# A change to a kernel

A Trainium2 kernel in Tile. Each change is traced through the code before it is run; then its result is given, and at the end why.

## The kernel

This version passes the check below.

~~~python
from contextlib import ExitStack, contextmanager
import numpy as np
import concourse.bass as bass
import concourse.tile as tile
from concourse import mybir
from concourse.masks import make_identity
from concourse._compat import with_exitstack
F32 = mybir.dt.float32
F32R = mybir.dt.float32r
BF16 = mybir.dt.bfloat16
AF = mybir.ActivationFunctionType
ALU = mybir.AluOpType
AX = mybir.AxisListType
PSUM = bass.MemoryType.PSUM
DRAM = bass.MemoryType.DRAM
P = 128
T = 512
C = 256
H = 16
HD = 16
L = 32
E = 16
S = 64
F = 512
NS = E * S
NB = T // P
EPS = 1e-5
SCALE = L ** -0.5
NEG = -1.0e30
OFF = (0, 512, 1024, 896)
VW = HD + 1
class Bufs:
    def __init__(self, pool, **bufs):
        self.pool, self.bufs = pool, bufs
    def tile(self, shape, dt=F32, tag=None, name=None):
        return self.pool.tile(shape, dt, tag=tag, name=name or tag, bufs=self.bufs.get(tag, 1))
def merge(streams):
    live = []
    for span, steps in streams:
        steps = list(steps)
        if steps:
            live.append([span[0], (span[1] - span[0]) / len(steps), steps])
    while live:
        s = min(live, key=lambda v: v[0])
        s[2].pop(0)()
        s[0] += s[1]
        if not s[2]:
            live.remove(s)
@with_exitstack
def tile_block(ctx: ExitStack, tc: tile.TileContext, a, out):
    nc = tc.nc
    x_in = a["x"]
    B = x_in.shape[0]
    psum = {}
    @contextmanager
    def psum_banks(**bufs):
        with tc.tile_pool(name="pp", bufs=1, space=PSUM) as pp:
            psum["pool"] = Bufs(pp, **bufs)
            yield
    def ps1(shape, name, tag="m"):
        return psum["pool"].tile(shape, F32, tag=tag, name=name)
    @contextmanager
    def sbuf(name, side=None, **bufs):
        with tc.tile_pool(name=name, bufs=1, side=side) as p:
            yield Bufs(p, **bufs)
    def enter(cm):
        return ctx.enter_context(cm)
    def split(hi, lo, src, lo_eng=None):
        nc.scalar.copy(hi, src)
        (lo_eng or nc.vector).tensor_tensor(lo, src, hi.bitcast(F32), ALU.subtract)
    def mm3(ps, a_hl, b_hl, first, last):
        (ah, al), (bh, bl) = a_hl, b_hl
        nc.tensor.matmul(ps, ah, bh, start=first, stop=False)
        nc.tensor.matmul(ps, ah, bl, start=False, stop=False)
        nc.tensor.matmul(ps, al, bh, start=False, stop=last)
    dp = Bufs(enter(tc.tile_pool(name="dp", bufs=1, space=DRAM)), qk_d=4)
    cp = enter(sbuf("cp"))
    ident = cp.tile([P, P], F32, "ident")
    make_identity(nc, ident)
    neghalf = cp.tile([P, 8], F32, "neghalf")
    nc.gpsimd.memset(neghalf, -0.5)
    bg_c = cp.tile([P, E * 4], F32, "bg_c")
    bu_c = cp.tile([P, E * 4], F32, "bu_c")
    def layernorm_stats(pool, src, n, tag):
        mv = pool.tile([P, n, 2], F32, tag + "mv")
        for i in range(n):
            st = pool.tile([P, 6], F32, tag + "st")
            nc.vector.bn_stats(st, src[:, i, :])
            nc.vector.bn_aggr(mv[:, i, :], st)
        rs = pool.tile([P, n], F32, tag + "rs")
        nc.gpsimd.tensor_scalar(rs, mv[:, :, 1], EPS, None, ALU.add)
        nc.gpsimd.tensor_tensor(rs, rs, neghalf[:, :n], ALU.pow)
        return mv, rs
    def normalise(dst, src, n, mv, rs):
        for i in range(n):
            nc.vector.tensor_scalar(
                dst[:, i, :], src[:, i, :], mv[:, i, 0:1], rs[:, i : i + 1], ALU.subtract, ALU.mult
            )
    x1_d = [dp.tile([P, NB, C], F32, f"x1_{b}") for b in range(B)]
    ec_d = [dp.tile([P, 8, T], F32, f"ec_{b}") for b in range(B)]
    se_pool = tc.tile_pool(name="sp", bufs=1, side="right")
    sep = Bufs(se_pool.__enter__())
    se = [sep.tile([P, 2, NS], F32R, f"se{i}") for i in range(2)]
    g_b = sep.tile([P, C], F32, "g_b")
    b_b = sep.tile([P, C], F32, "b_b")
    att = ExitStack()
    ac = att.enter_context(sbuf("ac"))
    att.enter_context(psum_banks(m=3, s1=2, s2=2, pv=1))
    identb = ac.tile([P, P], BF16, "identb")
    make_identity(nc, identb)
    maskb = ac.tile([P, P], BF16, "maskb")
    nc.gpsimd.memset(maskb, 0.0)
    nc.gpsimd.affine_select(
        out=maskb, in_=maskb, pattern=[[-1, P]], compare_op=ALU.is_ge, fill=NEG, base=0, channel_multiplier=1
    )
    cosT = ac.tile([P, T], F32, "cosT")
    sinT = ac.tile([P, T], F32, "sinT")
    wq = [ac.tile([P, 2, 2 * C], F32R, f"wq{i}") for i in range(2)]
    wk = [ac.tile([P, 2, 2 * C], F32R, f"wk{i}") for i in range(2)]
    wv = [ac.tile([P, 2, C], F32R, f"wv{i}") for i in range(2)]
    wo = [ac.tile([P, 2, C], F32R, f"wo{i}") for i in range(2)]
    qb_c = ac.tile([P, 4], F32, "qb_c")
    kb_c = ac.tile([P, 4], F32, "kb_c")
    wqkb_c = ac.tile([P, 1], F32, "wqkb_c")
    M1 = ac.tile([P, P], F32, "M1")
    M2 = ac.tile([P, P], F32, "M2")
    JT = ac.tile([P, P], F32, "JT")
    bo_b = ac.tile([P, C], F32, "bo_b")
    with sbuf("setup") as sp:
        def small(src, shape, name):
            t = sp.tile(shape, F32, name)
            nc.sync.dma_start(t, src)
            return t
        cw = small(a["c_attn_w"].rearrange("(n p) c -> p n c", p=P), [P, 6, C], "cw")
        q2l = small(a["q2l_w"], [L, HD], "q2l")
        kv2l = small(a["kv2l_w"], [L, HD], "kv2l")
        l2o = small(a["l2o_w"], [HD, L], "l2o")
        bm16 = small(a["bm16"], [P, 8], "bm16")
        bm32 = small(a["bm32"], [P, 4], "bm32")
        wqk = small(a["wqk_w"], [L, L], "wqk")
        Jm = small(a["j"], [P, P], "Jm")
        nc.sync.dma_start(JT, a["jt"])
        nc.sync.dma_start(cosT, a["cos"])
        nc.sync.dma_start(sinT, a["sin"])
        cproj = small(a["cproj_w"].rearrange("(n p) c -> p n c", p=P), [P, 2, C], "cproj")
        cpb = small(a["cproj_b"].partition_broadcast(P), [P, C], "cpb")
        cb = sp.tile([P, 6], F32, "cb")
        nc.scalar.dma_start(cb, a["c_attn_b"].rearrange("(n p) -> p n", p=P), allow_slow_non_contiguous=True)
        def column(src, n, name, t=None):
            if t is None:
                t = sp.tile([P, 1], F32, name)
            for i in range(P // n):
                nc.scalar.dma_start(t[i * n : (i + 1) * n, :], src.rearrange("(p o) -> p o", o=1))
            return t
        q2lb_c = column(a["q2l_b"], L, "q2lb_c")
        kv2lb_c = column(a["kv2l_b"], L, "kv2lb_c")
        column(a["wqk_b"], L, "wqkb", wqkb_c)
        kvb = sp.tile([L, 1], F32, "kvb")
        nc.scalar.dma_start(kvb, a["kv2l_b"].rearrange("(p o) -> p o", o=1))
        l2ob = sp.tile([HD, 1], F32, "l2ob")
        nc.scalar.dma_start(l2ob, a["l2o_b"].rearrange("(p o) -> p o", o=1))
        def tiled(src, k, rep, n, name):
            t = sp.tile([k, rep, n], F32, name)
            nc.vector.tensor_copy(t, src.unsqueeze(1).to_broadcast([k, rep, n]))
            return t.rearrange("k r n -> k (r n)")
        def blockdiag(lhs, rhs, n, mask, dst):
            nh = mask.shape[1]
            pt = ps1([P, n], "bd_p")
            nc.tensor.matmul(pt, lhs, rhs, start=True, stop=True)
            rep = sp.tile([P, n], F32, f"{dst.tensor.name}_r")
            nc.vector.tensor_copy(rep, pt)
            nc.vector.tensor_tensor(
                dst.rearrange("p (h n) -> p h n", n=n),
                rep.unsqueeze(1).to_broadcast([P, nh, n]),
                mask.unsqueeze(2).to_broadcast([P, nh, n]),
                ALU.mult,
            )
            return dst
        i32 = ident[:L, :L]
        BDq = blockdiag(tiled(q2l, L, 8, HD, "q2l_t"), i32, L, bm16, sp.tile([P, C], F32, "BDq"))
        kv_t = tiled(kv2l, L, 8, HD, "kv_t")
        BDk = blockdiag(kv_t, i32, L, bm16, sp.tile([P, C], F32, "BDk"))
        for dst, BD, base, bcol, lb in ((wq, BDq, 0, qb_c, q2lb_c), (wk, BDk, 2, kb_c, kv2lb_c)):
            for cc in range(2):
                pt = ps1([P, 2 * C], "wp")
                for hf in range(2):
                    nc.tensor.matmul(
                        pt[:, hf * C : (hf + 1) * C],
                        cw[:, base + hf, cc * P : (cc + 1) * P],
                        BD,
                        start=True,
                        stop=True,
                    )
                split(dst[0][:, cc, :], dst[1][:, cc, :], pt)
            pt = ps1([P, 4], "wbp")
            for j in range(4):
                nc.tensor.matmul(
                    pt[:, j : j + 1],
                    BD[:, (j % 2) * P : (j % 2 + 1) * P],
                    cb[:, base + j // 2 : base + j // 2 + 1],
                    start=True,
                    stop=True,
                )
            nc.vector.tensor_scalar(bcol, pt, lb, None, ALU.add)
        pt = ps1([L, HD], "l2op")
        nc.tensor.transpose(pt, l2o, ident[:HD, :HD])
        l2oT = sp.tile([L, HD], F32, "l2oT")
        nc.vector.tensor_copy(l2oT, pt)
        BDg = blockdiag(kv_t, l2oT, HD, bm16, sp.tile([P, P], F32, "BDg"))
        for cc in range(2):
            pt = ps1([P, C], "wvp")
            for hf in range(2):
                nc.tensor.matmul(
                    pt[:, hf * P : (hf + 1) * P], cw[:, 4 + hf, cc * P : (cc + 1) * P], BDg, start=True, stop=True
                )
            split(wv[0][:, cc, :], wv[1][:, cc, :], pt)
        blockdiag(tiled(wqk, L, 4, L, "wqk_t"), i32, L, bm32, M1)
        pt = ps1([P, P], "m2p")
        nc.tensor.matmul(pt, Jm, M1, start=True, stop=True)
        nc.vector.tensor_copy(M2, pt)
        l2oT8 = tiled(l2oT, L, 8, HD, "l2oT8")
        i16 = tiled(ident[:HD, :HD], HD, 8, HD, "i16")
        pt = ps1([P, 2], "cvp")
        for hf in range(2):
            col = pt[:, hf : hf + 1]
            nc.tensor.matmul(col, BDg, cb[:, 4 + hf : 5 + hf], start=True, stop=False)
            nc.tensor.matmul(col, l2oT8, kvb, start=False, stop=False)
            nc.tensor.matmul(col, i16, l2ob, start=False, stop=True)
        cv = sp.tile([P, 2], F32, "cv")
        nc.vector.tensor_copy(cv, pt)
        woT = sp.tile([P, 2, C], F32, "woT")
        for cc in range(2):
            pt = ps1([P, C], "cpp")
            for n in range(2):
                nc.tensor.transpose(pt[:, n * P : (n + 1) * P], cproj[:, n, cc * P : (cc + 1) * P], ident)
            nc.vector.tensor_copy(woT[:, cc, :], pt)
            split(wo[0][:, cc, :], wo[1][:, cc, :], woT[:, cc, :])
        pt = ps1([P, C], "bop")
        for cc in range(2):
            nc.tensor.matmul(
                pt, cv[:, cc : cc + 1].to_broadcast([P, P]), woT[:, cc, :], start=(cc == 0), stop=(cc == 1)
            )
        nc.vector.tensor_tensor(bo_b, pt, cpb, ALU.add)
    ap = att.enter_context(
        sbuf("ap", xt=2, xT0=2, xT1=2, V=2, y=2, rc=2, rs=2, qkhl=3, Q3=3, mx=2, nm=2, nr=2, pr=3, rz=2, lnmv=2, lnst=2,
             lnrs=2)
    )
    k3s = []
    for i in range(3):
        k3 = ap.tile([98, 4, T], F32R, f"K3_{i}")
        nc.gpsimd.memset(k3[96:98].bitcast(F32), 1.0)
        k3s.append(k3)
    seq = {}
    stacks = {}
    def load(b):
        xt = ap.tile([P, NB, C], F32, "xt")
        nc.sync.dma_start(xt, x_in[b].rearrange("(n p) c -> p n c", p=P))
        seq[b] = {"xt": xt}
    def transposed(src, hl, cc):
        pt = ps1([P, T], "xtp")
        for n in range(NB):
            nc.tensor.transpose(pt[:, n * P : (n + 1) * P], src[:, n, cc * P : (cc + 1) * P], ident)
        split(hl[0][:, cc, :], hl[1][:, cc, :], pt)
    def prologue(b):
        s = seq[b]
        xt = s["xt"]
        s["xT"] = xT = [ap.tile([P, 2, T], F32R, f"xT{i}") for i in range(2)]
        yield lambda: transposed(xt, xT, 0)
        yield lambda: transposed(xt, xT, 1)
        s["V"] = V = ap.tile([P, NB, H, VW], F32, "V")
        s["y"] = ap.tile([P, NB, C], F32, "y")
        def values(n2):
            if n2 == 0:
                nc.gpsimd.tensor_tensor(xt, xt, bo_b.unsqueeze(1).to_broadcast([P, NB, C]), ALU.add)
                nc.gpsimd.memset(V[:, :, :, HD : HD + 1], 1.0)
            pt = ps1([P, 2, C], "vp")
            for i in range(2):
                n = n2 * 2 + i
                blk = slice(n * P, (n + 1) * P)
                for cc in range(2):
                    mm3(pt[:, i, :], [t[:, cc, blk] for t in xT], [t[:, cc, :] for t in wv], cc == 0, cc == 1)
            nc.scalar.copy(V[:, n2 * 2 : n2 * 2 + 2, :, :HD], pt.rearrange("p n (h d) -> p n h d", d=HD))
        yield lambda: values(0)
        yield lambda: values(1)
    def project(g):
        b, j = divmod(g, 4)
        xT = seq[b]["xT"]
        Q3 = ap.tile([98, 4, T], F32R, "Q3")
        K3 = k3s[g % len(k3s)]
        stacks[g] = Q3, K3
        for w, bcol in ((wq, qb_c), (wk, kb_c)):
            st = {}
            def latent(cc, w=w, bcol=bcol, st=st):
                if cc == 0:
                    st["pt"] = ps1([P, T], "qkp")
                pt = st["pt"]
                mm3(pt, [t[:, cc, j * P : (j + 1) * P] for t in w], [t[:, cc, :] for t in xT], cc == 0, cc == 1)
                if cc == 1:
                    st["c"] = ap.tile([P, T], F32, "rc")
                    st["s"] = ap.tile([P, T], F32, "rs")
                    nc.vector.scalar_tensor_tensor(st["s"], pt, bcol[:, j : j + 1], sinT, ALU.add, ALU.mult)
                    nc.vector.scalar_tensor_tensor(st["c"], pt, bcol[:, j : j + 1], cosT, ALU.add, ALU.mult)
            def rotate(w=w, st=st):
                pr = ps1([P, T], "ropep")
                o = ap.tile([P, 2, T], F32R, "qkhl")
                if w is wq:
                    nc.tensor.matmul(pr, M2, st["s"], start=True, stop=False)
                    nc.tensor.matmul(pr, M1, st["c"], start=False, stop=True)
                    nc.scalar.activation(o[:, 0, :], pr, AF.Identity, bias=wqkb_c)
                    nc.vector.scalar_tensor_tensor(
                        o[:, 1, :], pr, wqkb_c, o[:, 0, :].bitcast(F32), ALU.add, ALU.subtract
                    )
                else:
                    nc.tensor.matmul(pr, JT, st["s"], start=True, stop=True)
                    nc.vector.tensor_tensor(st["c"], pr, st["c"], ALU.add)
                    nc.scalar.copy(o[:, 0, :], st["c"])
                    nc.gpsimd.tensor_tensor(o[:, 1, :], st["c"], o[:, 0, :].bitcast(F32), ALU.subtract)
                d = dp.tile([2, L, 4, T], F32, "qk_d")
                for i in range(2):
                    nc.sync.dma_start(d[i].rearrange("l h t -> h l t"), o[:, i, :].bitcast(F32))
                both = d.rearrange("i l h t -> (i l) h t")
                if w is wq:
                    nc.sync.dma_start(Q3[0:64].bitcast(F32), both)
                    nc.sync.dma_start(Q3[64:96].bitcast(F32), d[0])
                else:
                    nc.sync.dma_start(K3[0:32].bitcast(F32), d[0])
                    nc.sync.dma_start(K3[32:96].bitcast(F32), both)
            yield lambda f=latent: f(0)
            yield lambda f=latent: f(1)
            yield rotate
    def pass1(g):
        Q3, K3 = stacks[g]
        mx = ap.tile([P, 4, NB], F32, "mx")
        def block(qb, h0, nh):
            n = (qb + 1) * P
            pt = ps1([P, nh, n], "s1", tag="s1")
            for i in range(nh):
                nc.tensor.matmul(
                    pt[:, i, :], Q3[0:96, h0 + i, qb * P : (qb + 1) * P], K3[0:96, h0 + i, :n], start=True, stop=False
                )
                nc.tensor.matmul(pt[:, i, qb * P :], identb, maskb, start=False, stop=True)
            nc.vector.tensor_reduce(mx[:, h0 : h0 + nh, qb], pt, AX.X, ALU.max)
        for qb in range(NB):
            nh = (4, 2, 1, 1)[qb]
            for h0 in range(0, 4, nh):
                yield lambda v=(qb, h0, nh): block(*v)
        def finish():
            nm = ap.tile([P, 2, 4, NB], F32R, "nm")
            nc.vector.tensor_scalar(nm[:, 0], mx, -1.0, None, ALU.mult)
            nc.vector.scalar_tensor_tensor(nm[:, 1], mx, -1.0, nm[:, 0].bitcast(F32), ALU.mult, ALU.subtract)
            pt = ps1([32, P], "nmp")
            nc.tensor.transpose(pt, nm.rearrange("p i h q -> p (i h q)").bitcast(F32), ident)
            nr = ap.tile([32, P], F32R, "nr")
            nc.vector.tensor_copy(nr, pt)
            for i in range(2):
                nc.sync.dma_start(
                    Q3[96 + i : 97 + i].rearrange("o h (q t) -> o (h q) t", t=P).bitcast(F32),
                    nr[i * 16 : (i + 1) * 16, :].bitcast(F32),
                )
        yield finish
    probs = {}
    def pass2(g, hp):
        Q3, K3 = stacks[g]
        pr = probs[g, hp] = ap.tile([P, 2, 1280], F32, "pr")
        st = {}
        def block(i, k):
            h = hp * 2 + i
            if k == 0:
                if i == 0:
                    st["pm"] = ps1([P, 2, C], "s2m", tag="s2")
                parts, dst = ((2, st["pm"][:, i, :]),), pr[:, :, 1024:]
                pt = st["pm"] if i == 1 else None
            elif k == 1:
                pt = ps1([P, T], "s2a", tag="s2")
                parts, dst = ((0, pt),), pr[:, i, :512]
            else:
                pt = ps1([P, T], "s2b", tag="s2")
                parts, dst = ((1, pt[:, :384]), (3, pt[:, 384:])), pr[:, i, 512:1024]
            for kb, o in parts:
                nc.tensor.matmul(o, K3[:, h, kb * P : (kb + 1) * P], Q3[:, h, kb * P :], start=True, stop=True)
            if pt is not None:
                nc.scalar.activation(dst, pt, AF.Exp, scale=SCALE)
        for i, k in ((0, 0), (1, 0), (0, 1), (0, 2), (1, 1), (1, 2)):
            yield lambda v=(i, k): block(*v)
        def causal():
            for kb in (2, 0, 1, 3):
                blk = pr[:, :, OFF[kb] : OFF[kb] + P]
                nc.gpsimd.affine_select(
                    out=blk,
                    in_=blk,
                    pattern=[[0, 2], [1, P]],
                    compare_op=ALU.is_ge,
                    fill=0.0,
                    base=0,
                    channel_multiplier=-1,
                )
        yield causal
    def pv(g, hp):
        b, j = divmod(g, 4)
        V, y = seq[b]["V"], seq[b]["y"]
        pr = probs.pop((g, hp))
        st = {}
        def block(qb, i):
            if "po" not in st:
                st["po"] = ps1([P, NB, 2, VW], "pv", tag="pv")
            po = st["po"]
            for kb in range(qb + 1):
                o = OFF[kb] + (qb - kb) * P
                nc.tensor.matmul(
                    po[:, qb, i, :],
                    pr[:, i, o : o + P],
                    V[:, kb, j * 4 + hp * 2 + i, :],
                    start=(kb == 0),
                    stop=(kb == qb),
                )
            if (qb, i) == (NB - 1, 1):
                rz = ap.tile([P, NB, 2], F32, "rz")
                nc.vector.reciprocal(rz, po[:, :, :, HD])
                c0 = (j * 4 + hp * 2) * HD
                nc.vector.tensor_tensor(
                    y[:, :, c0 : c0 + 2 * HD].rearrange("p q (h d) -> p q h d", d=HD),
                    po[:, :, :, :HD],
                    rz.unsqueeze(3).to_broadcast([P, NB, 2, HD]),
                    ALU.mult,
                )
        for qb in range(NB):
            for i in range(2):
                yield lambda v=(qb, i): block(*v)
    def epilogue(b):
        s = seq.pop(b)
        y, xb = s["y"], s["xt"]
        yT = [ap.tile([P, 2, T], F32R, f"yT{i}") for i in range(2)]
        yield lambda: transposed(y, yT, 0)
        yield lambda: transposed(y, yT, 1)
        def outproj(n2):
            pt = ps1([P, 2, C], "op")
            for i in range(2):
                blk = slice((n2 * 2 + i) * P, (n2 * 2 + i + 1) * P)
                for cc in range(2):
                    mm3(pt[:, i, :], [t[:, cc, blk] for t in yT], [t[:, cc, :] for t in wo], cc == 0, cc == 1)
            nc.vector.tensor_tensor(xb[:, n2 * 2 : n2 * 2 + 2, :], pt, xb[:, n2 * 2 : n2 * 2 + 2, :], ALU.add)
        yield lambda: outproj(0)
        yield lambda: outproj(1)
        def norm():
            mv, rs = layernorm_stats(ap, xb, NB, "ln")
            x1 = ap.tile([P, NB, C], F32, "x1")
            normalise(x1, xb, NB, mv, rs)
            nc.sync.dma_start(x1_d[b], x1)
        yield norm
    def slot_prep():
        sg = ap.tile([P, C], F32, "sg")
        sb = ap.tile([P, C], F32, "sb")
        sc_c = ap.tile([P, 1], F32, "sc_c")
        def first():
            nc.sync.dma_start(sg, a["slot_g"].partition_broadcast(P))
            nc.sync.dma_start(sb, a["slot_b"].partition_broadcast(P))
            nc.sync.dma_start(sc_c, a["scale"].partition_broadcast(P))
            nc.sync.dma_start(g_b, a["norm_g"].partition_broadcast(P))
            nc.sync.dma_start(b_b, a["norm_b"].partition_broadcast(P))
            for dst, name in ((bg_c, "bg"), (bu_c, "bu")):
                t = ap.tile([E * 4, P], F32, name + "_s")
                nc.sync.dma_start(t, a[name].rearrange("e (n f) -> (e n) f", f=P))
                pt = ps1([P, E * 4], name + "_p")
                nc.tensor.transpose(pt, t, ident[: E * 4, : E * 4])
                nc.vector.tensor_copy(dst, pt)
        yield first
        def pair(k):
            sr = ap.tile([P, 2, C], F32, "sr")
            rows = a["slot_embeds"].rearrange("e s d -> (e s) d").rearrange("(n p) d -> p n d", p=P)
            nc.sync.dma_start(sr, rows[:, 2 * k : 2 * k + 2, :])
            mv, rs = layernorm_stats(ap, sr, 2, "se")
            normalise(sr, sr, 2, mv, rs)
            nc.gpsimd.tensor_tensor(sr, sr, sg.unsqueeze(1).to_broadcast([P, 2, C]), ALU.mult)
            nc.gpsimd.tensor_tensor(sr, sr, sb.unsqueeze(1).to_broadcast([P, 2, C]), ALU.add)
            nc.vector.tensor_scalar(sr, sr, sc_c, None, ALU.mult)
            pt = ps1([P, 2, 2 * P], "sep")
            for dc in range(2):
                for i in range(2):
                    nc.tensor.transpose(
                        pt[:, dc, i * P : (i + 1) * P], sr[:, i, dc * P : (dc + 1) * P], ident
                    )
            sl = slice(k * 2 * P, (k + 1) * 2 * P)
            split(se[0][:, :, sl], se[1][:, :, sl], pt)
        for k in range(4):
            yield lambda k=k: pair(k)
    def steps(*gens):
        for g in gens:
            yield from g
    load(0)
    merge([((0, 1), prologue(0))])
    G = 4 * B
    for g in range(G + 3):
        b, j = divmod(g, 4)
        if j == 0 and b + 1 < B:
            load(b + 1)
        streams = []
        if 0 <= g - 2 < G:
            streams.append(((0.0, 1.0), steps(pass2(g - 2, 0), pass2(g - 2, 1))))
        if g < G:
            streams.append(((0.0, 0.5), project(g)))
        if j == 2 and b + 1 < B:
            streams.append(((0.5, 1.0), prologue(b + 1)))
        if 0 <= g - 1 < G:
            streams.append(((0.1, 0.75), pass1(g - 1)))
        late = [pv(g - 3, 1)] if 0 <= g - 3 < G else []
        if late and (g - 3) % 4 == 3:
            late.append(epilogue((g - 3) // 4))
        if late:
            streams.append(((0.0, 0.5), steps(*late)))
        if 0 <= g - 2 < G:
            streams.append(((0.6, 1.0), pv(g - 2, 0)))
        if g == 3:
            streams.append(((0.0, 1.0), slot_prep()))
        merge(streams)
    att.close()
    qp = enter(sbuf("qp", q=5))
    wstack = ExitStack()
    wp = wstack.enter_context(sbuf("wp", w=4))
    slots = [None] * 4
    def expert_weights(e):
        ws = []
        for name, n in (("Wg", 2), ("Wu", 2), ("Wd", 4)):
            t = wp.tile([P, n, 2 * F // n], F32, "w")
            nc.sync.dma_start(t, a[name][e].rearrange("(n p) f -> p n f", p=P))
            ws.append(t)
        return ws
    with psum_banks(m=3, lp=3, ed=2), sbuf(
        "rp", x1=1, xh0=2, xh1=2, xnT0=2, xnT1=2, lt=2, rm=2, nms=2, sums=2, ed0=2, ed1=2, ex=2, rz1=2, mn=2, lnmv=2,
        lnst=2, lnrs=2,
    ) as rp:
        def prepare(b):
            r = {}
            def norm():
                x1 = rp.tile([P, NB, C], F32, "x1")
                nc.sync.dma_start(x1, x1_d[b])
                mv, rs = layernorm_stats(rp, x1, NB, "ln")
                normalise(x1, x1, NB, mv, rs)
                nc.gpsimd.tensor_tensor(x1, x1, g_b.unsqueeze(1).to_broadcast([P, NB, C]), ALU.mult)
                nc.gpsimd.tensor_tensor(x1, x1, b_b.unsqueeze(1).to_broadcast([P, NB, C]), ALU.add)
                r["xh"] = [rp.tile([P, NB, C], F32R, f"xh{i}") for i in range(2)]
                split(r["xh"][0], r["xh"][1], x1, nc.gpsimd)
                r["xn"] = x1
                r["xT"] = [rp.tile([P, 2, T], F32R, f"xnT{i}") for i in range(2)]
            def turn(cc):
                pt = ps1([P, T], "xntp")
                for n in range(NB):
                    nc.tensor.transpose(
                        pt[:, n * P : (n + 1) * P], r["xn"][:, n, cc * P : (cc + 1) * P], ident
                    )
                split(r["xT"][0][:, cc, :], r["xT"][1][:, cc, :], pt)
            return r, [norm, lambda: turn(0), lambda: turn(1)]
        def route(b, r):
            lt = rp.tile([P, 8, T], F32, "lt")
            rm = rp.tile([P, T], F32, "rm")
            nms = rp.tile([P, 8], F32, "nms")
            sums = rp.tile([P, 8], F32, "sums")
            eds, exs = {}, {}
            def logits(sc):
                pt = ps1([P, T], "lp", tag="lp")
                for cc in range(2):
                    mm3(
                        pt,
                        [t[:, cc, sc * P : (sc + 1) * P] for t in se],
                        [t[:, cc, :] for t in r["xT"]],
                        cc == 0,
                        cc == 1,
                    )
                nc.vector.tensor_reduce(nms[:, sc : sc + 1], pt, AX.X, ALU.max, negate=True)
                nc.scalar.copy(lt[:, sc, :], pt)
                if sc == 0:
                    nc.vector.tensor_copy(rm, pt)
                else:
                    nc.vector.tensor_tensor(rm, pt, rm, ALU.max)
                ex = exs[sc] = rp.tile([P, T], F32, "ex")
                nc.scalar.activation(
                    ex, lt[:, sc, :], AF.Exp, bias=nms[:, sc : sc + 1], accum_out=sums[:, sc : sc + 1]
                )
                rz = rp.tile([P, 1], F32, "rz1")
                nc.vector.reciprocal(rz, sums[:, sc : sc + 1])
                nc.gpsimd.tensor_scalar(ex, ex, rz, None, ALU.mult)
            def turn(sc):
                if sc % 2 == 0:
                    eds[sc // 2] = [rp.tile([P, NB, 2 * P], F32R, f"ed{i}") for i in range(2)]
                ed, ex = eds[sc // 2], exs.pop(sc)
                pt = ps1([P, NB, P], "edp", tag="ed")
                for n in range(NB):
                    nc.tensor.transpose(pt[:, n, :], ex[:, n * P : (n + 1) * P], ident)
                sl = slice((sc % 2) * P, (sc % 2 + 1) * P)
                split(ed[0][:, :, sl], ed[1][:, :, sl], pt)
            def gather(q):
                ed = eds.pop(q)
                pt = ps1([P, 2, 2 * P], "slp")
                for dc in range(2):
                    for n in range(NB):
                        mm3(
                            pt[:, dc, :],
                            [t[:, n, dc * P : (dc + 1) * P] for t in r["xh"]],
                            [t[:, n, :] for t in ed],
                            n == 0,
                            n == NB - 1,
                        )
                if slots[q] is None:
                    slots[q] = qp.tile([P, 2, 4, B, S], F32, "q")
                nc.scalar.copy(slots[q][:, :, :, b, :], pt.rearrange("p c (e s) -> p c e s", s=S))
            def combine():
                pt = ps1([P, NB, P], "rmp")
                for n in range(NB):
                    nc.tensor.transpose(pt[:, n, :], rm[:, n * P : (n + 1) * P], ident)
                mn = rp.tile([P, NB], F32, "mn")
                nc.vector.tensor_reduce(mn, pt, AX.X, ALU.max)
                pt = ps1([P, T], "bcp")
                for n in range(NB):
                    nc.tensor.matmul(
                        pt[:, n * P : (n + 1) * P],
                        mn[:, n : n + 1].to_broadcast([P, P]),
                        ident,
                        start=True,
                        stop=True,
                    )
                nc.scalar.copy(rm, pt)
            def weights(h):
                sl = slice(h * 4, (h + 1) * 4)
                for sc in range(h * 4, h * 4 + 4):
                    (nc.gpsimd if sc % 2 else nc.vector).tensor_tensor(lt[:, sc, :], lt[:, sc, :], rm, ALU.subtract)
                nc.scalar.activation(lt[:, sl, :], lt[:, sl, :], AF.Exp)
                nc.sync.dma_start(ec_d[b][:, sl, :], lt[:, sl, :])
            main = []
            for sc in range(8 + 3):
                if sc < 8:
                    main.append(lambda sc=sc: logits(sc))
                if 0 <= sc - 2 < 8:
                    main.append(lambda sc=sc: turn(sc - 2))
                if sc >= 4 and sc % 2 == 0:
                    main.append(lambda sc=sc: gather((sc - 4) // 2))
            return main, [combine, lambda: weights(0), lambda: weights(1)]
        r, first = prepare(0)
        merge([((0, 1), first)])
        rest = []
        for b in range(B):
            main, after = route(b, r)
            streams = [((0, 1), main), ((0, 0.4), rest)]
            if b + 1 < B:
                r, nxt = prepare(b + 1)
                streams.append(((0.3, 1.0), nxt))
            merge(streams)
            rest = after
        merge([((0, 1), rest)])
        ahead = {0: expert_weights(0)}
    se_pool.__exit__(None, None, None)
    NT = B * S
    eo = [None] * 4
    ecs = {}
    def prefetch(b):
        ecs[b] = qp.tile([P, 8, T], F32, "q")
        nc.sync.dma_start(ecs[b], ec_d[b])
    with psum_banks(m=8), sbuf("ep", wh=5, wl=5, sh=2, sl=2, hh=6, hl=6, g=3, bd=2) as ep:
        def halves(e, w):
            d = {}
            for i, t in enumerate(w):
                h, l = (ep.tile(list(t.shape), F32R, k) for k in ("wh", "wl"))
                split(h, l, t, nc.gpsimd)
                d[i] = [h, l]
            q = slots[e // 4]
            s = [ep.tile([P, 2, NT], F32R, k) for k in ("sh", "sl")]
            src = q[:, :, e % 4].rearrange("p c b s -> p c (b s)")
            split(s[0], s[1], src, nc.gpsimd)
            bd = ep.tile([P, C], F32, "bd")
            nc.sync.dma_start(bd, a["bd"][e].partition_broadcast(P))
            return d, s, bd
        for e in range(E):
            if e + 1 < E:
                ahead[e + 1] = expert_weights(e + 1)
            d, s, bd = halves(e, ahead.pop(e))
            h = []
            for f in range(4):
                pts = []
                for w in (d[0], d[1]):
                    pt = ps1([P, NT], "gup")
                    for cc in range(2):
                        mm3(
                            pt,
                            [t[:, cc, f * P : (f + 1) * P] for t in w],
                            [t[:, cc, :] for t in s],
                            cc == 0,
                            cc == 1,
                        )
                    pts.append(pt)
                g = ep.tile([P, NT], F32, "g")
                k = e * 4 + f
                nc.scalar.activation(g, pts[0], AF.Gelu, bias=bg_c[:, k : k + 1])
                nc.vector.scalar_tensor_tensor(g, pts[1], bu_c[:, k : k + 1], g, ALU.add, ALU.mult)
                h.append([ep.tile([P, NT], F32R, k2) for k2 in ("hh", "hl")])
                split(h[f][0], h[f][1], g)
            if e % 4 == 0:
                eo[e // 4] = qp.tile([P, 2, B, C], F32, "q")
            dst = eo[e // 4][:, (e % 4) // 2]
            for tb in range(NT // P):
                pt = ps1([P, C], "eop")
                for f in range(4):
                    mm3(
                        pt,
                        [t[:, tb * P : (tb + 1) * P] for t in h[f]],
                        [t[:, f, :] for t in d[2]],
                        f == 0,
                        f == 3,
                    )
                o = (e % 2) * S
                for i in range(2):
                    nc.vector.tensor_tensor(
                        dst[o : o + S, 2 * tb + i, :], pt[i * S : (i + 1) * S, :], bd[i * S : (i + 1) * S, :], ALU.add
                    )
        prefetch(0)
    wstack.close()
    with psum_banks(m=8), sbuf("fp", x1=2, es0=2, es1=2, z=2, rz=2, o=2, lnmv=2, lnst=2, lnrs=2) as fp:
        oss = []
        for i in range(2):
            t = [fp.tile([P, 8, C + 2], F32R, f"os{i}{k}") for k in range(2)]
            nc.gpsimd.memset(t[0][:, :, C:].bitcast(F32), 1.0)
            nc.gpsimd.memset(t[1][:, :, C:].bitcast(F32), 0.0)
            oss.append(t)
        for b in range(B):
            x1 = fp.tile([P, NB, C], F32, "x1")
            nc.sync.dma_start(x1, x1_d[b])
            ec = ecs.pop(b)
            es = [fp.tile([P, 8, T], F32R, f"es{i}") for i in range(2)]
            os_ = oss[b % 2]
            for q in range(4):
                sl = slice(2 * q, 2 * q + 2)
                split(es[0][:, sl, :], es[1][:, sl, :], ec[:, sl, :])
                split(os_[0][:, sl, :C], os_[1][:, sl, :C], eo[q][:, :, b, :], nc.gpsimd)
            if b + 1 < B:
                prefetch(b + 1)
            z = fp.tile([P, NB, C], F32, "z")
            for n in range(NB):
                pt = ps1([P, C + 2], "fop")
                blk = slice(n * P, (n + 1) * P)
                for sc in range(8):
                    mm3(pt, [t[:, sc, blk] for t in es], [t[:, sc, :] for t in os_], sc == 0, sc == 7)
                rz = fp.tile([P, 1], F32, "rz")
                nc.vector.reciprocal(rz, pt[:, C : C + 1])
                nc.vector.scalar_tensor_tensor(z[:, n, :], pt[:, :C], rz, x1[:, n, :], ALU.mult, ALU.add)
            mv, rs = layernorm_stats(fp, z, NB, "ln")
            o = fp.tile([P, NB, C], F32, "o")
            normalise(o, z, NB, mv, rs)
            nc.sync.dma_start(out[b].rearrange("(n p) c -> p n c", p=P), o)
_ATTN = ["x", "c_attn_w", "c_attn_b", "q2l_w", "q2l_b", "kv2l_w", "kv2l_b", "l2o_w", "l2o_b", "wqk_w", "wqk_b",
         "cproj_w", "cproj_b"]
_FFN = ["norm_g", "norm_b", "slot_g", "slot_b", "scale", "slot_embeds", "Wg", "bg", "Wu", "bu", "Wd", "bd"]
def _shape_constants():
    inv = np.float32(1.0) / np.power(np.float32(10000.0), np.arange(0, L, 2, dtype=np.float32) / np.float32(L))
    fr = np.outer(np.arange(T, dtype=np.float32), inv.astype(np.float32)).astype(np.float32)
    cos = np.tile(np.repeat(np.cos(fr), 2, axis=1).T, (4, 1)).astype(np.float32)
    sin = np.tile(np.repeat(np.sin(fr), 2, axis=1).T, (4, 1)).astype(np.float32)
    j = np.zeros((P, P), np.float32)
    for i in range(0, P, 2):
        j[i, i + 1] = -1.0
        j[i + 1, i] = 1.0
    r = np.arange(P)
    bm16 = (r[:, None] // 16 == np.arange(8)[None]).astype(np.float32)
    bm32 = (r[:, None] // 32 == np.arange(4)[None]).astype(np.float32)
    return {"cos": cos, "sin": sin, "j": j, "jt": np.ascontiguousarray(j.T), "bm16": bm16, "bm32": bm32}
def kernel(**inputs):
    import concourse.bacc as bacc
    from concourse.bass_utils import run_bass_kernel_spmd
    nc = bacc.Bacc("TRN2", target_bir_lowering=False, num_devices=1)
    arrays, aps = {}, {}
    src = {n: inputs[f"L0_attn_{n}"] for n in _ATTN}
    src.update({n: inputs[f"L0_ffn_{n}"] for n in _FFN})
    src.update(_shape_constants())
    for n, v in src.items():
        v = np.ascontiguousarray(v)
        arrays[f"in_{n}_dram"] = v
        aps[n] = nc.dram_tensor(f"in_{n}_dram", v.shape, mybir.dt.from_np(v.dtype), kind="ExternalInput").ap()
    o = nc.dram_tensor("out_0_dram", aps["x"].shape, F32, kind="ExternalOutput").ap()
    with tile.TileContext(nc) as tc:
        tile_block(tc, aps, o)
    r = run_bass_kernel_spmd(nc, [arrays], core_ids=[0])
    return r.results[0]["out_0_dram"]
~~~

## The check

Each version is built for the chip and then run in the instruction-level simulator with its race detector on. The run must end, and the outputs must be finite and agree with the reference within bounds. A version can fail by a data race, a semaphore race, a deadlock, NaN or inf, wrong values, a read of memory that it has not written, or a refusal by the build. The simulator fills memory that was never written with NaN and refuses most reads of bytes that still belong to an earlier tile. Tile gives a tile its slot at its first write; tiles of one tag take their slots in the order in which the code first writes them, while other ready work may be reordered; a deadlock over slots is found when the kernel is built.

## Change 1, to the kernel above

~~~diff
--- before.py
+++ after.py
@@ -1,3 +1,4 @@
+import math
 from contextlib import ExitStack, contextmanager
 import numpy as np
 import concourse.bass as bass
@@ -8,6 +9,7 @@
 F32 = mybir.dt.float32
 F32R = mybir.dt.float32r
 BF16 = mybir.dt.bfloat16
+FP16 = mybir.dt.float16
 AF = mybir.ActivationFunctionType
 ALU = mybir.AluOpType
 AX = mybir.AxisListType
@@ -28,7 +30,12 @@
 SCALE = L ** -0.5
 NEG = -1.0e30
 OFF = (0, 512, 1024, 896)
-VW = HD + 1
+VW = 3 * HD + 1
+SHIFT = 12 * math.log(2.0) / SCALE
+LAG = 2
+LO_ON_DVE = (True, False, False, False)
+ATT_BANKS = {"m": 3, "s1": 2, "s2": 2, "pv": 1}
+SPAN = {"project": (0.0, 0.5), "pass1": (0.1, 0.75)}
 class Bufs:
     def __init__(self, pool, **bufs):
         self.pool, self.bufs = pool, bufs
@@ -105,7 +112,7 @@
     b_b = sep.tile([P, C], F32, "b_b")
     att = ExitStack()
     ac = att.enter_context(sbuf("ac"))
-    att.enter_context(psum_banks(m=3, s1=2, s2=2, pv=1))
+    att.enter_context(psum_banks(**ATT_BANKS))
     identb = ac.tile([P, P], BF16, "identb")
     make_identity(nc, identb)
     maskb = ac.tile([P, P], BF16, "maskb")
@@ -242,7 +249,7 @@
             )
         nc.vector.tensor_tensor(bo_b, pt, cpb, ALU.add)
     ap = att.enter_context(
-        sbuf("ap", xt=2, xT0=2, xT1=2, V=2, y=2, rc=2, rs=2, qkhl=3, Q3=3, mx=2, nm=2, nr=2, pr=3, rz=2, lnmv=2, lnst=2,
+        sbuf("ap", xt=2, xT0=2, xT1=2, V=2, y=2, rc=2, rs=2, qkhl=3, Q3=3, mx=2, nm=2, nr=2, pr=2, ph=4, pl=4, rz=2, ys=2, lnmv=2, lnst=2,
              lnrs=2)
     )
     k3s = []
@@ -267,19 +274,25 @@
         s["xT"] = xT = [ap.tile([P, 2, T], F32R, f"xT{i}") for i in range(2)]
         yield lambda: transposed(xt, xT, 0)
         yield lambda: transposed(xt, xT, 1)
-        s["V"] = V = ap.tile([P, NB, H, VW], F32, "V")
+        s["V"] = V = ap.tile([P, NB, H, VW], BF16, "V")
         s["y"] = ap.tile([P, NB, C], F32, "y")
         def values(n2):
             if n2 == 0:
                 nc.gpsimd.tensor_tensor(xt, xt, bo_b.unsqueeze(1).to_broadcast([P, NB, C]), ALU.add)
-                nc.gpsimd.memset(V[:, :, :, HD : HD + 1], 1.0)
+                nc.gpsimd.memset(V[:, :, :, VW - 1 :], 1.0)
             pt = ps1([P, 2, C], "vp")
             for i in range(2):
                 n = n2 * 2 + i
                 blk = slice(n * P, (n + 1) * P)
                 for cc in range(2):
                     mm3(pt[:, i, :], [t[:, cc, blk] for t in xT], [t[:, cc, :] for t in wv], cc == 0, cc == 1)
-            nc.scalar.copy(V[:, n2 * 2 : n2 * 2 + 2, :, :HD], pt.rearrange("p n (h d) -> p n h d", d=HD))
+            v1, v2, v3 = (V[:, n2 * 2 : n2 * 2 + 2, :, i * HD : (i + 1) * HD] for i in range(3))
+            pt = pt.rearrange("p n (h d) -> p n h d", d=HD)
+            res = ap.tile([P, 2, H, HD], F32, "vr")
+            nc.scalar.copy(v1, pt)
+            nc.vector.tensor_tensor(res, pt, v1, ALU.subtract)
+            nc.scalar.copy(v2, res)
+            nc.gpsimd.tensor_tensor(v3, res, v2, ALU.subtract)
         yield lambda: values(0)
         yield lambda: values(1)
     def project(g):
@@ -346,8 +359,9 @@
                 yield lambda v=(qb, h0, nh): block(*v)
         def finish():
             nm = ap.tile([P, 2, 4, NB], F32R, "nm")
-            nc.vector.tensor_scalar(nm[:, 0], mx, -1.0, None, ALU.mult)
-            nc.vector.scalar_tensor_tensor(nm[:, 1], mx, -1.0, nm[:, 0].bitcast(F32), ALU.mult, ALU.subtract)
+            nc.vector.tensor_scalar(mx, mx, -1.0, SHIFT, ALU.mult, ALU.add)
+            nc.vector.tensor_copy(nm[:, 0], mx)
+            nc.vector.tensor_tensor(nm[:, 1], mx, nm[:, 0].bitcast(F32), ALU.subtract)
             pt = ps1([32, P], "nmp")
             nc.tensor.transpose(pt, nm.rearrange("p i h q -> p (i h q)").bitcast(F32), ident)
             nr = ap.tile([32, P], F32R, "nr")
@@ -359,32 +373,22 @@
                 )
         yield finish
     probs = {}
-    def pass2(g, hp):
+    outs = {}
+    def pass2(g, h):
         Q3, K3 = stacks[g]
-        pr = probs[g, hp] = ap.tile([P, 2, 1280], F32, "pr")
-        st = {}
-        def block(i, k):
-            h = hp * 2 + i
-            if k == 0:
-                if i == 0:
-                    st["pm"] = ps1([P, 2, C], "s2m", tag="s2")
-                parts, dst = ((2, st["pm"][:, i, :]),), pr[:, :, 1024:]
-                pt = st["pm"] if i == 1 else None
-            elif k == 1:
-                pt = ps1([P, T], "s2a", tag="s2")
-                parts, dst = ((0, pt),), pr[:, i, :512]
-            else:
-                pt = ps1([P, T], "s2b", tag="s2")
-                parts, dst = ((1, pt[:, :384]), (3, pt[:, 384:])), pr[:, i, 512:1024]
-            for kb, o in parts:
+        pr = ap.tile([P, 1280], F32, "pr")
+        ph = ap.tile([P, 1280], FP16, "ph")
+        pl = ap.tile([P, 1280], FP16, "pl")
+        probs[g, h] = ph, pl
+        def block(k):
+            n = (512, 512, 256)[k]
+            pt = ps1([P, n], "s2", tag="s2")
+            for kb, o in (((0, pt),), ((1, pt[:, :384]), (3, pt[:, 384:])) if k == 1 else (), ((2, pt),))[k]:
                 nc.tensor.matmul(o, K3[:, h, kb * P : (kb + 1) * P], Q3[:, h, kb * P :], start=True, stop=True)
-            if pt is not None:
-                nc.scalar.activation(dst, pt, AF.Exp, scale=SCALE)
-        for i, k in ((0, 0), (1, 0), (0, 1), (0, 2), (1, 1), (1, 2)):
-            yield lambda v=(i, k): block(*v)
-        def causal():
-            for kb in (2, 0, 1, 3):
-                blk = pr[:, :, OFF[kb] : OFF[kb] + P]
+            nc.scalar.activation(pr[:, k * 512 : k * 512 + n], pt, AF.Exp, scale=SCALE)
+        def finish():
+            for blk in (pr[:, : 2 * T].rearrange("p (a b) -> p a b", a=2)[:, :, :P],
+                        pr[:, OFF[3] : OFF[3] + 2 * P].rearrange("p (a b) -> p a b", a=2)):
                 nc.gpsimd.affine_select(
                     out=blk,
                     in_=blk,
@@ -394,38 +398,47 @@
                     base=0,
                     channel_multiplier=-1,
                 )
-        yield causal
-    def pv(g, hp):
+            nc.scalar.copy(ph, pr)
+            (nc.vector if LO_ON_DVE[h] else nc.gpsimd).tensor_tensor(pl, pr, ph, ALU.subtract)
+        yield lambda: block(0)
+        yield lambda: block(1)
+        yield lambda: (block(2), finish())
+    def pv(g, h):
         b, j = divmod(g, 4)
         V, y = seq[b]["V"], seq[b]["y"]
-        pr = probs.pop((g, hp))
-        st = {}
-        def block(qb, i):
-            if "po" not in st:
-                st["po"] = ps1([P, NB, 2, VW], "pv", tag="pv")
-            po = st["po"]
+        parts = probs.pop((g, h))
+        i = h % 2
+        def block(qb):
+            if i == 0 and qb == 0:
+                outs[g, h // 2] = ps1([P, NB, 2, VW], "pv", tag="pv")
+            po = outs[g, h // 2]
             for kb in range(qb + 1):
                 o = OFF[kb] + (qb - kb) * P
-                nc.tensor.matmul(
-                    po[:, qb, i, :],
-                    pr[:, i, o : o + P],
-                    V[:, kb, j * 4 + hp * 2 + i, :],
-                    start=(kb == 0),
-                    stop=(kb == qb),
+                for t in parts:
+                    nc.tensor.matmul(
+                        po[:, qb, i, :],
+                        t[:, o : o + P],
+                        V[:, kb, j * 4 + h, :],
+                        start=(kb == 0 and t is parts[0]),
+                        stop=(kb == qb and t is parts[1]),
+                    )
+            if i == 1 and qb == NB - 1:
+                del outs[g, h // 2]
+                rz = ap.tile([P, NB, 2], F32, "rz")
+                ys = ap.tile([P, NB, 2, HD], F32, "ys")
+                nc.vector.reciprocal(rz, po[:, :, :, VW - 1])
+                nc.vector.tensor_reduce(
+                    ys, po[:, :, :, : 3 * HD].rearrange("p q h (i d) -> p q h d i", d=HD), AX.X, ALU.add
                 )
-            if (qb, i) == (NB - 1, 1):
-                rz = ap.tile([P, NB, 2], F32, "rz")
-                nc.vector.reciprocal(rz, po[:, :, :, HD])
-                c0 = (j * 4 + hp * 2) * HD
+                c0 = (j * 4 + h - 1) * HD
                 nc.vector.tensor_tensor(
                     y[:, :, c0 : c0 + 2 * HD].rearrange("p q (h d) -> p q h d", d=HD),
-                    po[:, :, :, :HD],
+                    ys,
                     rz.unsqueeze(3).to_broadcast([P, NB, 2, HD]),
                     ALU.mult,
                 )
         for qb in range(NB):
-            for i in range(2):
-                yield lambda v=(qb, i): block(*v)
+            yield lambda qb=qb: block(qb)
     def epilogue(b):
         s = seq.pop(b)
         y, xb = s["y"], s["xt"]
@@ -443,9 +456,8 @@
         yield lambda: outproj(1)
         def norm():
             mv, rs = layernorm_stats(ap, xb, NB, "ln")
-            x1 = ap.tile([P, NB, C], F32, "x1")
-            normalise(x1, xb, NB, mv, rs)
-            nc.sync.dma_start(x1_d[b], x1)
+            normalise(xb, xb, NB, mv, rs)
+            nc.sync.dma_start(x1_d[b], xb)
         yield norm
     def slot_prep():
         sg = ap.tile([P, C], F32, "sg")
@@ -495,20 +507,19 @@
             load(b + 1)
         streams = []
         if 0 <= g - 2 < G:
-            streams.append(((0.0, 1.0), steps(pass2(g - 2, 0), pass2(g - 2, 1))))
+            streams.append(((0.0, 1.0), steps(*(pass2(g - 2, h) for h in range(4)))))
         if g < G:
-            streams.append(((0.0, 0.5), project(g)))
+            streams.append((SPAN["project"], project(g)))
         if j == 2 and b + 1 < B:
             streams.append(((0.5, 1.0), prologue(b + 1)))
         if 0 <= g - 1 < G:
-            streams.append(((0.1, 0.75), pass1(g - 1)))
-        late = [pv(g - 3, 1)] if 0 <= g - 3 < G else []
-        if late and (g - 3) % 4 == 3:
-            late.append(epilogue((g - 3) // 4))
-        if late:
-            streams.append(((0.0, 0.5), steps(*late)))
+            streams.append((SPAN["pass1"], pass1(g - 1)))
+        if 0 <= g - 3 < G:
+            streams.append(((0.0, 0.5), steps(*(pv(g - 3, h) for h in range(4 - LAG, 4)))))
+            if (g - 3) % 4 == 3:
+                streams.append(((0.5, 1.0), epilogue((g - 3) // 4)))
         if 0 <= g - 2 < G:
-            streams.append(((0.6, 1.0), pv(g - 2, 0)))
+            streams.append(((0.5, 1.0), steps(*(pv(g - 2, h) for h in range(4 - LAG)))))
         if g == 3:
             streams.append(((0.0, 1.0), slot_prep()))
         merge(streams)
~~~

### Trace

1. The diff, hunk by hunk.
   - Imports and constants: adds `math` and `FP16`. `VW` goes from 17 to 49. `SHIFT`, `LAG = 2`, `LO_ON_DVE`, `ATT_BANKS` and `SPAN` are new. The PSUM split stays 3+2+2+1.
   - `ap` pool: `pr` 3→2, with new `ph=4`, `pl=4`, `ys=2`. Tag `vr` takes the default of 1.
   - `values`: V becomes BF16 in three parts plus a ones column.
   - `pass1.finish`: `mx` is rewritten in place with `SHIFT` added, then split into `nm`.
   - `pass2`: one head per call, writing `pr`, `ph` and `pl`. There are two `affine_select` calls.
   - `pv`: one head per call, two heads sharing a bank through `outs`, then a reduce into `ys`.
   - `epilogue.norm`: normalises `xb` in place and drops tag `x1`.
   - Main loop: per-head streams. The epilogue becomes its own stream at (0.5, 1.0).

2. V. `[P, 4, 16, 49]` BF16 is 6272 B. Parts lie at columns 0, 16 and 32, with ones at 48 from `V[:, :, :, VW - 1 :]`. `v1`, `v2` and `v3` cover 0..47 for both `n2` values, so every column is written. GpSimd reads only `res` and `v2`, both in SBUF. `pt` in PSUM is read by ScalarE and VectorE. Some V slices start at an odd multiple of 2 bytes, and the Trainium skill's SBUF page requires only element-size alignment. No unwritten byte here.

3. Shift and range. `SHIFT * SCALE` is 12 ln 2, so kept probabilities peak near 4096, inside FP16. The ones column carries the same factor, and the reciprocal divides it out. `nm[:, 0]` plus `nm[:, 1]` reproduces the shifted `mx`. Do masked future entries overflow FP16? `affine_select` zeroes them before `nc.scalar.copy(ph, pr)`.

4. `pass2` indices. k=0 fills 0..511 (kb 0). k=1 fills 512..895 (kb 1) and 896..1023 (kb 3). k=2 fills 1024..1279 (kb 2). The first select covers 0..127 and 512..639; the second covers 896..1023 and 1024..1151. These are the four diagonal blocks. The conditional inside the tuple binds only to its middle element, so each k picks the right parts.

5. `pv` bank. 4·2·49·4 = 1568 B fits a 2048 B bank. At qb=0: hi with start, then lo with stop. At qb=3: eight matmuls, only the first with start. Groups run one after another, so a start that clears the bank's written-bits hits only closed groups; the data stays. Heads 2 and 3 of g-3 run at 0, .0625, …, .4375, and heads 0 and 1 of g-2 begin at .5, so the single `pv` bank is never wanted by two open tiles. The operands are FP16 against BF16; the Trainium skill does not say such a pair is refused. The reduce reads one PSUM tensor and writes FP32.

6. Space in the attention phase, since V, `vr` and `ys` grew. Bytes per partition, small tiles padded to 32, in `ap`:
   - xt 8192, xT0/xT1 16384, V 12544, y 8192, vr 2048: 47360.
   - rc+rs 8192, qkhl 12288, Q3 24576, K3_0..2 24576: running 116992.
   - mx 128, nm 256, nr 1024, pr 10240, ph 10240, pl 10240: 149120.
   - rz 64, ys 1024, yT0/yT1 8192, the ln tags 192: 158592.
   - slot_prep: sg, sb 2048, sc_c 32, bg_s, bu_s 1024, sr 2048, stats 96: 163840.

7. Pools open beside `ap`.
   - `ac`: identb+maskb 512, cosT+sinT 4096, wq 8192, wk 8192, wv 4096, wo 4096, three columns 96, M1/M2/JT 1536, bo_b 1024: 31840.
   - `sp` on the right: se 16384, g_b+b_b 2048: 18432.
   - `cp`: 512+32+512 = 1056.
   - Total 163840+31840+18432+1056 = 215168 B.
   
   The Trainium skill's SBUF page gives about 208 KiB usable per partition, 224 minus the 16 KiB descriptor scratch: 212992 B. The total is 2176 B over.

8. Does the same count let the earlier version through? Its V was 8704 (3840 less), `vr` and `ys` were absent (3072 less), `pr` was 3·10240, equal to the new pr+ph+pl, and `x1` added 4096. That gives 215168−3840−3072+4096 = 212352 B, or 640 B below 212992. The count agrees with the passing code and puts the growth of 2816 B past the limit. The `setup` pool is closed before `ap` opens, so it changes nothing.

9. Epilogue timing. Take g=6, if B is at least 3. `load(2)`, issued at g=4, needs the slot of xt 0 (`xt=2`), held until `epilogue(0)`'s `norm` and its DMA. Formerly the epilogue finished before .5. Now `prologue(2)` and `epilogue(0)` both start at .5, and the prologue stands earlier in `streams`. `transposed(xt2)` therefore first-writes an `m` bank ahead of the epilogue's `m` tiles. Those follow in tag order, so the norm waits for them, they wait for xt 2, and xt 2 waits for the norm. That is a slot cycle. B is not printed; the `q` tile `[P, 2, 4, B, S]` matching `[P, 8, T]` at B=8 suggests it is large.

10. The remaining places. `seq.pop` in `epilogue` runs when its stream is listed, after `pv(g-3, …)` has taken V and y. The last y write, at .4375, precedes the transposes. In-place `normalise` reads and writes the same elements through one pattern, and the DMA then reads `xb` under Tile's tracking.

11. Weighing. Arithmetic and indices hold. Two build-time faults stand: the SBUF total of 215168 B against 212992 B, which depends on no schedule and not on B, and the slot cycle at g=6, which needs B ≥ 3. The space fault ranks first, because the pools must fit before slots can be served. The forecast is that the build refuses the kernel for lack of SBUF, with the slot deadlock as second candidate should the real limit be slightly higher.

Verdict before the run: the build refuses it (chance of passing: 6 in 100).

### Result

The version was refused by the build.

~~~text
ValueError: Not enough space for pool "ap" with 160 kb per partition, max_allocated=0 in MemoryType.SB. There was 157.71875 kb per partition left
  Pool allocated at kernel.py:71
  line 787, in kernel: tile_block(tc, aps, o)
  line 71, in sbuf: with tc.tile_pool(name=name, bufs=1, side=side) as p:
~~~

## Trying a fix

Steps 6 to 8 found it: pool "ap" needs 160 kb against 157.71875 kb left, 2336 B short. `qkhl=2` frees 4096 B and keeps every new operand. Step 9's cycle among `xt`, `m` and `norm` is mended too: the epilogue rejoins the early `pv` stream.

~~~diff
--- before.py
+++ after.py
@@ -250,5 +250,5 @@
         nc.vector.tensor_tensor(bo_b, pt, cpb, ALU.add)
     ap = att.enter_context(
-        sbuf("ap", xt=2, xT0=2, xT1=2, V=2, y=2, rc=2, rs=2, qkhl=3, Q3=3, mx=2, nm=2, nr=2, pr=2, ph=4, pl=4, rz=2, ys=2, lnmv=2, lnst=2,
+        sbuf("ap", xt=2, xT0=2, xT1=2, V=2, y=2, rc=2, rs=2, qkhl=2, Q3=3, mx=2, nm=2, nr=2, pr=2, ph=4, pl=4, rz=2, ys=2, lnmv=2, lnst=2,
              lnrs=2)
     )
@@ -516,7 +516,8 @@
             streams.append((SPAN["pass1"], pass1(g - 1)))
         if 0 <= g - 3 < G:
-            streams.append(((0.0, 0.5), steps(*(pv(g - 3, h) for h in range(4 - LAG, 4)))))
+            late = [pv(g - 3, h) for h in range(4 - LAG, 4)]
             if (g - 3) % 4 == 3:
-                streams.append(((0.5, 1.0), epilogue((g - 3) // 4)))
+                late.append(epilogue((g - 3) // 4))
+            streams.append(((0.0, 0.5), steps(*late)))
         if 0 <= g - 2 < G:
             streams.append(((0.5, 1.0), steps(*(pv(g - 2, h) for h in range(4 - LAG)))))
~~~

The pool shrinks to 156 kb, 1760 B below what was left. A `qkhl` tile waits only for the DMAs of the tile two earlier, so no cycle arises. The thirteen late steps all start before .5, hence `norm` frees `xt` 0 before `prologue(2)` takes an `m` bank. What remains is a fault that the space error hid, the FP16 and BF16 operand pair or the precision of the three-part V being the likeliest. Chance of passing: 85 in 100.

The patched version passed the check.

The run confirms that the patched pool fits and the build and simulator pass; the patched version was not run on a chip. The patch cures the space fault. It gives up the third `qkhl` slot and the epilogue's own stream at (0.5, 1.0). Letting `yT0` and `yT1` share the `xT0` and `xT1` tags would free 8192 B, but no run tried it, and it would add slot waits between prologue and epilogue. No run tested the epilogue hunk alone, so its need is not proven. The feared hidden fault did not appear.

## Why change 1 failed

The deciding rule, that a pool must fit in what the open pools leave, comes from the message. Before the change the same count gives 161024 B for `ap`, 480 B under what is left. That slack alone protected these lines: the change took 4096 B away with `x1` but added 6912 B in V, `vr` and `ys`.

On a chip. The build refuses this version, so no program exists and nothing reaches a chip.

The trace in hindsight. The forecast was right, by the right cause. Steps 6 to 8 decided it; step 6's "163840" is the pool's size exactly.

The margins are false. Step 7: "2176 B over"; the message gives 163840 − 161504 = 2336. Step 8: "640 B below"; it is 161504 − 161024 = 480. Both rest on 212992 B less 51328 B for the other pools, or 161664 left. The message leaves 160 B less, which no printed line explains. Step 11 repeats 215168 B against 212992 B.

The first result settles the space doubt, and the patched run shows that the build and the simulator accept the FP16 and BF16 operand pair of step 5. Step 9's slot cycle was never run by itself, and B is not printed. The patched version has no such cycle: its epilogue is again listed in the stream that ends at .5, ahead of the prologue.

To carry over. When a change widens a tile or adds tags in a nearly full pool, sum that pool tag by tag, with slot counts and padding, before and after. Here 2816 B of growth met 480 B of slack, and temporaries used once for setup counted in full.
